# A change to a kernel

A Trainium2 kernel in raw Bass. Each change is traced through the code before it is run; then its result is given, and at the end why.

## The inputs

The reference program's inputs, by name, type and shape:

~~~text
x: float32 [4, 256, 128]
ctx_1024: float32 [4, 256, 128]
L0_attn_Wq: float32 [128, 128]
L0_attn_Wk: float32 [128, 128]
L0_attn_Wv: float32 [128, 128]
L0_attn_Wo: float32 [128, 128]
L0_xattn_W_kv: float32 [128, 256]
L0_xattn_W_q: float32 [128, 128]
L0_xattn_W_proj: float32 [128, 128]
L0_xattn_b_proj: float32 [128]
L0_ffn_gate_w: float32 [128, 8]
L0_ffn_w1: float32 [8, 128, 512]
L0_ffn_b1: float32 [8, 512]
L0_ffn_w2: float32 [8, 512, 128]
L0_ffn_b2: float32 [8, 128]
~~~

## The kernel

This version passes the check below.

~~~python
from contextlib import ExitStack
import concourse.bass as bass
from concourse import mybir
ALU = mybir.AluOpType
ACT = mybir.ActivationFunctionType
AX_X = mybir.AxisListType.X
F32 = mybir.dt.float32
BF16 = mybir.dt.bfloat16
U32 = mybir.dt.uint32
NB, S, D = 4, 256, 128
P = 128
NT = S // P
NH, HD = 16, 8
NG, GH = 4, 4
NE, TOPK, FF = 8, 2, 512
NC = FF // P
NPART = 3
ROWS = 96
MAXROW = 96
VW = 32
SCALE = float(HD) ** -0.5
EPS = 1e-5
UP_ALONE = 8
MASKED = -2.0 ** 100
FFN_HALVES = (-11, -3, 3, 10)
FFN_PACE = (2, 2, 2, 1)
LAG = 12
NJOB = 2 * NB
GRP_UNITS = (3, 4)
def plan():
    extra = {}
    def put(half, *step):
        extra.setdefault(half, []).append(step)
    start = [("ln_stats", 0, 0), ("ln_apply", 0, 0), ("ln_turn", 0, 0), ("ln_stats", 0, 1),
             ("ln_stats", 0, 2), ("ln_stats", 0, 3), ("ln_apply", 0, 1), ("init_stack", 0, 0), ("qk_self", 0, 0), ("ln_turn", 0, 1), ("constants", 0, 0), ("stack_write", 0, 0), ("stack_read", 0, 0),
             ("ln_apply", 0, 2), ("ln_apply", 0, 3), ("qk_self", 0, 1),
             ("ln_turn", 0, 2), ("ln_turn", 0, 3), ("ctx_turn", 1, 0), ("ctx_turn", 1, 1), ("ctx_turn", 1, 2),
             ("ctx_turn", 1, 3), ("init_v", 0, 0),
             ("init_stack", 0, 1), ("stack_write", 0, 1), ("stack_read", 0, 1), ("v_self", 0, 0), ("init_v", 0, 1)]
    for b in (2, 3):
        n = 8 * b - 16
        put(n + 1, "qk_self", 0, b)
        put(n + 7, "init_stack", 0, b)
        put(n + 9, "stack_write", 0, b)
        put(n + 11, "stack_read", 0, b)
        put(n + 13, "init_v", 0, b)
    for b in range(1, NB):
        put(8 * b + 1, "v_self", 0, b)
    for j in range(NJOB):
        s, b = divmod(j, NB)
        n = 2 * NG * j
        put(n + 2 * NG, "max_rows", s, b)
        m = n + LAG + 10
        put(m, "o_turn", s, b)
        put(m + 1, "o_back", s, b)
        put(m + 2, "o_proj", s, b)
        put(m + 2, "ln_stats", s + 1, b)
        put(m + 3, "ln_apply", s + 1, b)
        put(m + 4, "ln_turn", s + 1, b)
        if s == 0:
            put(m - 2, "k_cross", 1, b)
            put(m + 3, "stack_write_k", 1, b)
            put(m + 3, "v_cross", 1, b)
            put(m + 4, "stack_read_k", 1, b)
            put(m + 5, "q_cross", 1, b)
            put(m + 5, "stack_write", 1, b)
            put(m + 7, "stack_read", 1, b)
        else:
            put(m + 5, "route_mean", 2, b)
            put(m + 6, "route", 2, b)
            put(m + 7, "route_pick", 2, b)
    last = 2 * NG * NJOB + LAG
    for b, n in enumerate(FFN_HALVES):
        put(last + n, "moe_up", 0, b, 0)
        for q in range(1, 2 * TOPK):
            put(last + n + q * FFN_PACE[b] // 2, "moe_up", q // 2, b, q % 2)
            put(last + n + q * FFN_PACE[b] // 2, "moe_down", (q - 1) // 2, b, (q - 1) % 2)
        put(last + n + TOPK * FFN_PACE[b], "moe_down", TOPK - 1, b, 1)
        put(last + n + TOPK * FFN_PACE[b] + 1, "moe_out", 0, b)
    order = list(start)
    for half in range(last + 24):
        units = []
        for kind, m in (("scores_max", half), ("scores_exp", half - LAG)):
            n, h = divmod(m, 2)
            if 0 <= n < NJOB * NG:
                s, b = divmod(n // NG, NB)
                units += [(u - 2 * h, (kind, s, b, n % NG, u)) for u in range(2 * h, min(2 * h + 2, GRP_UNITS[s]))]
        order += [step for _, step in sorted(units, key=lambda unit: unit[0])]
        n, h = divmod(half - LAG - 2, 2)
        if 0 <= n < NJOB * NG:
            order.append(("values", *divmod(n // NG, NB), n % NG, h))
        order += extra.get(half, [])
    uses = {"ln_turn": 1, "qk_self": 2, "v_self": 1, "ctx_turn": 1, "k_cross": 1, "v_cross": 1, "q_cross": 1,
            "max_rows": 1, "o_turn": 2, "o_back": 1, "o_proj": 1, "route": 1}
    count, total, steps = [0, 0], 0, []
    a_unit = b_unit = 0
    norms = {}
    for kind, s, b, *g in order:
        misc = []
        for _ in range(uses.get(kind, 0)):
            bank = total % 2
            count[bank] += 1
            misc.append((bank, count[bank]))
            total += 1
        st = dict(kind=kind, s=s, b=b, g=g[0] if g else 0, u=g[1] if len(g) > 1 else 0, misc=misc, unit=0, norm=norms.get(kind, 0))
        if kind == "scores_max":
            st["unit"] = a_unit
            a_unit += 1
        if kind == "scores_exp":
            st["unit"] = b_unit
            b_unit += 1
        norms[kind] = norms.get(kind, 0) + 1
        steps.append(st)
    return steps, a_unit, b_unit
def a_units_until(job):
    return sum(NG * GRP_UNITS[j // NB] for j in range(job + 1))
def b_units_until(group):
    return sum(GRP_UNITS[n // (NG * NB)] for n in range(group + 1))
def build(nc, x, ctx_in, w_self, w_cross, b_proj, rope, gate_w, w1_biases, w2, out):
    steps, a_total, b_total = plan()
    use = {(st["kind"], st["s"], st["b"]): st["misc"] for st in steps if st["misc"]}
    scratch = nc.dram_tensor("scratch", [2, NB, 2, NPART, P, S], BF16).ap()
    with ExitStack() as ctx:
        def sb(name, shape, dt=F32):
            return ctx.enter_context(nc.sbuf_tensor(name, shape, dt))
        def sem(name):
            return ctx.enter_context(nc.semaphore(name))
        def sems(name, n=NB):
            return [sem(f"{name}{i}") for i in range(n)]
        res = sb("res", [P, NB, NT, D])
        ctx_tok = sb("ctx_tok", [P, NB, NT, D])
        wS = sb("wS", [P, 6, D])
        wC = sb("wC", [P, 4, D])
        gate_sb = sb("gate_sb", [P, NE])
        rope_sb = sb("rope_sb", [P, 2, S])
        bproj = sb("bproj", [P, D])
        ident = sb("ident", [P, P])
        ident16 = sb("ident16", [P, P], BF16)
        mask16 = sb("mask16", [P, GH, P], BF16)
        mask16T = sb("mask16T", [P, GH, P], BF16)
        ones = sb("ones", [P, P])
        neg_half = sb("neg_half", [P, NT])
        euler = sb("euler", [P, NE])
        stats = sb("stats", [P, NB, NT, 6])
        mv = sb("mv", [P, NB, NT, 2])
        rstd = sb("rstd", [P, NB, NT])
        xn = sb("xn", [P, NB, NT, D])
        xnT = sb("xnT", [P, NB, S])
        ctxT = sb("ctxT", [P, NB, S])
        rot = sb("rot", [P, 2, 2, 2, S])
        kc = sb("kc", [P, 2, S])
        parts = sb("parts", [P, NB, 2, NPART, S], BF16)
        stackQ = sb("stackQ", [MAXROW + 2, NB, NH, S], BF16)
        stackK = sb("stackK", [MAXROW + 2, NB, NH, S], BF16)
        V = sb("V", [P, NB, NT, NH, VW])
        negmax = sb("negmax", [P, NB, NH, NT])
        maxT = sb("maxT", [NT * NH, NB, 2, P], BF16)
        E = sb("E", [P, 3, GH, NT, S])
        oT = sb("oT", [P, 2, NG, S])
        rden = sb("rden", [P, 2, NT, NH])
        oN = sb("oN", [P, 2, NT, D])
        oNT = sb("oNT", [P, 2, S])
        seqsum = sb("seqsum", [P, NB, 1])
        small = sb("small", [P, NB, 8, NE])
        top_i = sb("top_i", [P, NB, NE], U32)
        b2row = sb("b2row", [1, NB, TOPK, D])
        NW = 4
        w1s = sb("w1s", [P, NW, FF + NC])
        w2s = sb("w2s", [P, NW, NC, D])
        hid = sb("hid", [P, 2, NC, S])
        psA = ctx.enter_context(nc.psum_tensor("psA", [P, 2, 512], F32))
        psB = ctx.enter_context(nc.psum_tensor("psB", [P, 2, 512], F32))
        psV = ctx.enter_context(nc.psum_tensor("psV", [P, 2, 512], F32))
        psM = ctx.enter_context(nc.psum_tensor("psM", [P, 2, 512], F32))
        def up_bank(q):
            if q < UP_ALONE:
                return psA[:, 0]
            return (psA[:, 0], psA[:, 1], psB[:, 0], psB[:, 1])[(q - UP_ALONE) % 4]
        def sum_bank(b):
            return psA[:, 1] if 2 * TOPK * b < UP_ALONE else psV[:, b % 2]
        x_in, ctx_loaded = sems("x_in"), sem("ctx_loaded")
        wS_in, wC_in, rope_in = sem("wS_in"), sem("wC_in"), sem("rope_in")
        gate_in, bproj_in = sem("gate_in"), sem("bproj_in")
        ones_set, ident_set, consts, stack_init, v_init = sem("ones_set"), sem("ident_set"), sem("consts"), sems("stack_init"), sem("v_init")
        misc_full, misc_taken = sems("misc_full", 2), sems("misc_taken", 2)
        var_ready, rstd_ready, xn_ready = sem("var_ready"), sem("rstd_ready"), sem("xn_ready")
        parts_self, parts_k, parts_q = sems("parts_self"), sems("parts_k"), sems("parts_q")
        scr_q, scr_k, part_written = sems("scr_q"), sems("scr_k"), sems("part_written", NB * NPART)
        q_in, k_in, maxrow_in = sems("q_in"), sems("k_in"), sems("maxrow_in")
        a_full, a_taken = sem("a_full"), sem("a_taken")
        b_full, b_taken = sem("b_full"), sem("b_taken")
        v_full, v_taken = sem("v_full"), sem("v_taken")
        oN_ready = sem("oN_ready")
        probs_ready = sem("probs_ready")
        seqrep, bias_added = sem("seqrep"), sem("bias_added")
        chosen, weights_ready = sem("chosen"), sem("weights_ready")
        b2_in, b2_scaled = sems("b2_in"), sem("b2_scaled")
        w1_in, w2_in, w2_scaled = sems("w1_in", NW), sems("w2_in", NW), sem("w2_scaled")
        up_full, gelu_done, down_done = sem("up_full"), sem("gelu_done"), sem("down_done")
        y_taken = sem("y_taken")
        stored = sem("stored")
        dve_own, pool_own, act_own = sem("dve_own"), sem("pool_own"), sem("act_own")
        block = ctx.enter_context(nc.Block())
        @block.sync
        def _(sp):
            for b in range(NB):
                sp.dma_start(res[:, b], x[b].rearrange("(t p) d -> p t d", p=P)).then_inc(x_in[b], 16)
                if b == 0:
                    sp.dma_start(wS[:, :, :], w_self).then_inc(wS_in, 16)
                    sp.dma_start(rope_sb[:, :, :], rope).then_inc(rope_in, 16)
            sp.dma_start(ctx_tok[:, :, :, :],
                         ctx_in.rearrange("b (t p) d -> p (b t) d", p=P)).then_inc(ctx_loaded, 16)
            sp.dma_start(wC[:, :, :], w_cross).then_inc(wC_in, 16)
            sp.dma_start(gate_sb[:, :], gate_w).then_inc(gate_in, 16)
            sp.dma_start(bproj[:, :], b_proj.partition_broadcast(P)).then_inc(bproj_in, 16)
            def write_parts(s, b, which, done):
                sp.dma_start(scratch[s, b, which].rearrange("i p t -> p i t"), parts[:, b, which]).then_inc(done, 16)
            def write_both(b, i):
                sp.dma_start(scratch[0, b, :, i].rearrange("w p t -> p w t"), parts[:, b, :, i]).then_inc(part_written[b * NPART + i], 16)
            def read_q(s, b, i):
                r = i * NPART * HD
                src = scratch[s, b, 0, i]
                thrice = bass.AP(src.tensor, src.offset, [[0, NPART], [NH * S, HD], [1, NH * S]])
                sp.dma_start(stackQ[r:r + NPART * HD, b], thrice).then_inc(q_in[b], 16)
            def read_k(s, b):
                for i in range(NPART):
                    r = i * NPART * HD
                    sp.dma_start(stackK[r:r + NPART * HD, b],
                                 scratch[s, b, 1].rearrange("i (d h) t -> (i d) h t", h=NH)).then_inc(k_in[b], 16)
            for st in steps:
                kind, s, b = st["kind"], st["s"], st["b"]
                if kind == "stack_write" and s == 0:
                    for i in range(NPART):
                        sp.wait_ge(parts_self[b], i + 1)
                        write_both(b, i)
                if kind == "stack_read" and s == 0:
                    sp.wait_ge(stack_init[b], 2)
                    for i in range(NPART - 1):
                        sp.wait_ge(part_written[b * NPART + i], 16)
                        read_q(s, b, i)
                    sp.wait_ge(part_written[b * NPART + NPART - 1], 16)
                    read_k(s, b)
                    read_q(s, b, NPART - 1)
                if kind == "stack_write_k":
                    sp.wait_ge(parts_k[b], NPART)
                    write_parts(s, b, 1, scr_k[b])
                if kind == "stack_read_k":
                    sp.wait_ge(b_full, b_units_until(NG * (b + 1) - 1))
                    sp.wait_ge(scr_k[b], 16)
                    read_k(s, b)
                if kind == "stack_write" and s == 1:
                    sp.wait_ge(parts_q[b], 1)
                    write_parts(s, b, 0, scr_q[b])
                if kind == "stack_read" and s == 1:
                    sp.wait_ge(scr_q[b], 16)
                    for i in range(NPART):
                        read_q(s, b, i)
                if kind == "max_rows":
                    sp.wait_ge(misc_taken[st["misc"][0][0]], st["misc"][0][1])
                    for i in range(2):
                        sp.dma_start(stackQ[MAXROW + i:MAXROW + i + 1, b].rearrange("o h (t q) -> o (h t) q", t=NT),
                                     maxT[:, b, i, :]).then_inc(maxrow_in[b], 16)
                if kind == "route_pick":
                    sp.wait_ge(chosen, b + 1)
                    for k in range(TOPK):
                        n = b * TOPK + k
                        e = sp.value_load(top_i[0:1, b, k:k + 1], min_val=0, max_val=NE - 1)
                        if n >= NW:
                            sp.wait_ge(down_done, 2 * (n - NW + 1))
                        sp.dma_start(w1s[:, n % NW, :],
                                     w1_biases[bass.ds(e, 1), 0:P].rearrange("e p f -> p (e f)")).then_inc(w1_in[n % NW], 16)
                        sp.dma_start(w2s[:, n % NW, :, :],
                                     w2[bass.ds(e, 1), 0:FF].rearrange("e (c p) d -> p (e c) d", p=P)).then_inc(w2_in[n % NW], 16)
                        sp.dma_start(b2row[:, b, k, :],
                                     w2[bass.ds(e, 1), FF:FF + 1].rearrange("e o d -> (e o) d")).then_inc(b2_in[b], 16)
                if kind == "moe_out":
                    sp.wait_ge(y_taken, b + 1)
                    sp.dma_start(out[b].rearrange("(t p) d -> p t d", p=P), res[:, b]).then_inc(stored, 16)
            sp.wait_ge(stored, 16 * NB)
        @block.gpsimd
        def _(pool):
            own = [0]
            def then(ins):
                own[0] += 1
                ins.then_inc(pool_own, 1)
                pool.wait_ge(pool_own, own[0])
            def split(src, dst, ready):
                pool.tensor_copy(dst[:, :, 0], src).then_inc(ready, 1)
                pool.wait_ge(ready, 1)
                then(pool.tensor_tensor(src, src, dst[:, :, 0], ALU.subtract))
                pool.tensor_copy(dst[:, :, 1], src).then_inc(ready, 1)
                pool.wait_ge(ready, 2)
                pool.tensor_tensor(dst[:, :, 2], src, dst[:, :, 1], ALU.subtract).then_inc(ready, 1)
            def constants():
                pool.memset(euler[:, :], 2.718281828459045).then_inc(consts, 1)
                then(pool.memset(ident16[:, :], 0.0))
                pool.affine_select(out=ident16[:, :], in_=ident16[:, :], compare_op=ALU.not_equal, fill=1.0, base=0,
                                   pattern=[[-1, P]], channel_multiplier=1).then_inc(consts, 1)
                for m, sign in ((mask16, 1), (mask16T, -1)):
                    then(pool.memset(m[:, :, :], 0.0))
                    pool.affine_select(out=m[:, :, :], in_=m[:, :, :], compare_op=ALU.is_ge, fill=MASKED, base=0,
                                       pattern=[[0, GH], [-sign, P]], channel_multiplier=sign).then_inc(consts, 1)
            pool.memset(ones[:, :], 1.0).then_inc(ones_set, 1)
            then(pool.memset(neg_half[:, :], -0.5))
            then(pool.memset(ident[:, :], 0.0))
            pool.affine_select(out=ident[:, :], in_=ident[:, :], compare_op=ALU.not_equal, fill=1.0, base=0,
                               pattern=[[-1, P]], channel_multiplier=1).then_inc(ident_set, 1)
            def init_v(b):
                then(pool.memset(V[:, b], 0.0))
                pool.memset(V[:, b, :, :, HD:HD + 1], 1.0).then_inc(v_init, 1)
                pool.wait_ge(v_init, b + 1)
            def init_stack(b):
                pool.memset(stackQ[0:ROWS, b].bitcast(F32), 0.0).then_inc(stack_init[b], 1)
                pool.memset(stackK[:, b].bitcast(F32), ONES16).then_inc(stack_init[b], 1)
            def rsqrt_var(n, b):
                pool.wait_ge(var_ready, n + 1)
                then(pool.tensor_scalar(rstd[:, b, :], mv[:, b, :, 1], EPS, None, ALU.add))
                pool.tensor_tensor(rstd[:, b, :], rstd[:, b, :], neg_half[:, :], ALU.pow).then_inc(rstd_ready, 1)
                pool.wait_ge(rstd_ready, n + 1)
            for st in steps:
                kind, s, b, g, misc = st["kind"], st["s"], st["b"], st["g"], st["misc"]
                if kind == "ln_stats":
                    rsqrt_var(st["norm"], b)
                if kind == "constants":
                    constants()
                if kind == "init_v":
                    init_v(b)
                if kind == "init_stack":
                    init_stack(b)
                if kind == "qk_self" and b >= 2:
                    for bank, k in misc:
                        pool.wait_ge(misc_taken[bank], k)
                    cs, sn = rot[:, b % 2, 0], rot[:, b % 2, 1]
                    then(pool.tensor_tensor(cs, cs, sn, ALU.add))
                    split(cs, parts[:, b], parts_self[b])
                if kind == "q_cross":
                    if b == 0:
                        pool.wait_ge(bproj_in, 16)
                    pool.wait_ge(xn_ready, NB + b + 1)
                    pool.tensor_tensor(res[:, b], res[:, b],
                                       bproj[:, :].rearrange("p (o d) -> p o d", o=1).to_broadcast([P, NT, D]),
                                       ALU.add).then_inc(bias_added, 1)
                if kind == "k_cross":
                    bank, k = misc[0]
                    pool.wait_ge(misc_taken[bank], k)
                    kk = kc[:, b % 2:b % 2 + 1]
                    split(kk, parts[:, b, 1:2], parts_k[b])
                if kind == "route":
                    bank, k = misc[0]
                    pool.wait_ge(misc_taken[bank], k)
                    pool.tensor_tensor(small[:, b, 1], euler[:, :], small[:, b, 0], ALU.pow).then_inc(probs_ready, 1)
                if kind == "moe_up" and s == 0 and g == 0:
                    pool.wait_ge(weights_ready, b + 1)
                    pool.wait_ge(b2_in[b], 16 * TOPK)
                    for k in range(TOPK):
                        pool.tensor_scalar(b2row[:, b, k], b2row[:, b, k], small[0:1, b, 6, k:k + 1], None,
                                           ALU.mult).then_inc(b2_scaled, 1)
        @block.vector
        def _(dve):
            own = [0]
            def then(ins):
                own[0] += 1
                ins.then_inc(dve_own, 1)
                dve.wait_ge(dve_own, own[0])
            def split(src, dst, ready):
                dve.tensor_copy(dst[:, :, 0], src).then_inc(ready, 1)
                dve.wait_ge(ready, 1)
                then(dve.tensor_tensor(src, src, dst[:, :, 0], ALU.subtract))
                dve.tensor_copy(dst[:, :, 1], src).then_inc(ready, 1)
                dve.wait_ge(ready, 2)
                dve.tensor_tensor(dst[:, :, 2], src, dst[:, :, 1], ALU.subtract).then_inc(ready, 1)
            for st in steps:
                kind, s, b, g, misc, unit = st["kind"], st["s"], st["b"], st["g"], st["misc"], st["unit"]
                job = s * NB + b
                if kind == "ln_stats":
                    if s == 0:
                        dve.wait_ge(x_in[b], 16)
                    for t in range(NT):
                        last = dve.bn_stats(stats[:, b, t, :], res[:, b, t, :])
                        if t == NT - 1:
                            then(last)
                    for t in range(NT):
                        last = dve.bn_aggr(mv[:, b, t, :], stats[:, b, t, :])
                    last.then_inc(var_ready, 1)
                if kind == "ln_apply":
                    dve.wait_ge(rstd_ready, st["norm"] + 1)
                    for t in range(NT):
                        last = dve.tensor_scalar(xn[:, b, t, :], res[:, b, t, :], mv[:, b, t, 0:1], rstd[:, b, t:t + 1],
                                                 ALU.subtract, ALU.mult)
                    last.then_inc(xn_ready, 1)
                if kind == "qk_self":
                    if b == 0:
                        dve.wait_ge(rope_in, 16)
                    for i, (bank, k) in enumerate(misc):
                        dve.wait_ge(misc_full[bank], k)
                        table = rope_sb[:, i:i + 1, :].to_broadcast([P, 2, S])
                        dve.tensor_tensor(rot[:, b % 2, i], psM[:, bank].rearrange("p (a t) -> p a t", a=2), table,
                                          ALU.mult).then_inc(misc_taken[bank], 1)
                    if b < 2:
                        for bank, k in misc:
                            dve.wait_ge(misc_taken[bank], k)
                        cs = rot[:, b % 2, 0]
                        then(dve.tensor_tensor(cs, cs, rot[:, b % 2, 1], ALU.add))
                        split(cs, parts[:, b], parts_self[b])
                if kind == "q_cross":
                    bank, k = misc[0]
                    dve.wait_ge(misc_full[bank], k)
                    qq, dst = rot[:, b % 2, 0, 0], parts[:, b, 0]
                    then(dve.tensor_copy(dst[:, 0], psM[:, bank, 0:S]))
                    dve.tensor_tensor(qq, psM[:, bank, 0:S], dst[:, 0], ALU.subtract).then_inc(misc_taken[bank], 1)
                    dve.wait_ge(misc_taken[bank], k)
                    then(dve.tensor_copy(dst[:, 1], qq))
                    dve.tensor_tensor(dst[:, 2], qq, dst[:, 1], ALU.subtract).then_inc(parts_q[b], 1)
                if kind == "scores_max":
                    u, bank = st["u"], unit % 2
                    dve.wait_ge(a_full, unit + 1)
                    if s == 0 and u == 0:
                        h, nh, t = g * GH, GH, 0
                    elif s == 0:
                        h, nh, t = g * GH + 2 * (u - 1), 2, 1
                    else:
                        h, nh, t = g * GH + 2 * (u % 2), 2, u // 2
                    dve.tensor_reduce(negmax[:, b, h:h + nh, t], psA[:, bank].rearrange("p (h k) -> p h k", h=nh),
                                      AX_X, ALU.max, negate=True).then_inc(a_taken, 1)
                if kind == "max_rows":
                    bank, k = misc[0]
                    dve.wait_ge(misc_full[bank], k)
                    if s == 1:
                        dve.wait_ge(maxrow_in[b], 32)
                    m = psM[0:NT * NH, bank, 0:P]
                    then(dve.tensor_copy(maxT[:, b, 0, :], m))
                    dve.tensor_tensor(maxT[:, b, 1, :], m, maxT[:, b, 0, :], ALU.subtract).then_inc(misc_taken[bank], 1)
                if kind == "o_turn":
                    for t, (bank, k) in enumerate(misc):
                        dve.wait_ge(misc_full[bank], k)
                        o = psM[:, bank].rearrange("p (h c) -> p h c", c=VW)
                        then(dve.reciprocal(rden[:, job % 2, t, :], o[:, :, HD]))
                        r = rden[:, job % 2, t, :].rearrange("p (h o) -> p h o", o=1).to_broadcast([P, NH, HD])
                        dve.tensor_tensor(oN[:, job % 2, t, :].rearrange("p (h c) -> p h c", c=HD), o[:, :, 0:HD], r,
                                          ALU.mult).then_inc(misc_taken[bank], 1)
                if kind == "o_proj":
                    bank, k = misc[0]
                    dve.wait_ge(misc_full[bank], k)
                    if s == 1:
                        dve.wait_ge(bias_added, b + 1)
                    y = psM[:, bank, 0:S].rearrange("p (t d) -> p t d", t=NT)
                    dve.tensor_tensor(res[:, b], res[:, b], y, ALU.add).then_inc(misc_taken[bank], 1)
                    dve.wait_ge(misc_taken[bank], k)
                if kind == "route_mean":
                    turned = use[("ln_turn", 2, b)][0]
                    dve.wait_ge(misc_taken[turned[0]], turned[1])
                    dve.tensor_scalar(xn[:, b, 0, :], ones[:, :], seqsum[:, b, 0:1], 1.0 / S, ALU.mult,
                                      ALU.mult).then_inc(seqrep, 1)
                if kind == "route":
                    bank, k = misc[0]
                    dve.wait_ge(misc_full[bank], k)
                    v = small[:, b]
                    then(dve.tensor_reduce(v[:, 3, 0:1], psM[:, bank, 0:NE], AX_X, ALU.max))
                    dve.tensor_scalar(v[:, 0], psM[:, bank, 0:NE], v[:, 3, 0:1], None,
                                      ALU.subtract).then_inc(misc_taken[bank], 1)
                if kind == "route_pick":
                    v = small[:, b]
                    dve.wait_ge(probs_ready, b + 1)
                    then(dve.max(v[:, 4], v[:, 1]))
                    dve.max_index(top_i[:, b, :], v[:, 4], v[:, 1]).then_inc(chosen, 1)
                    then(dve.tensor_tensor(v[:, 5, 0:1], v[:, 4, 0:1], v[:, 4, 1:2], ALU.add))
                    then(dve.reciprocal(v[:, 5, 1:2], v[:, 5, 0:1]))
                    dve.tensor_scalar(v[:, 6, 0:TOPK], v[:, 4, 0:TOPK], v[:, 5, 1:2], None,
                                      ALU.mult).then_inc(weights_ready, 1)
                    dve.wait_ge(weights_ready, b + 1)
                if kind == "moe_up" and g == 0:
                    n = b * TOPK + s
                    dve.wait_ge(w2_in[n % NW], 16 * (n // NW + 1))
                    dve.tensor_scalar(w2s[:, n % NW], w2s[:, n % NW], small[:, b, 6, s:s + 1], None,
                                      ALU.mult).then_inc(w2_scaled, 1)
                if kind == "moe_out":
                    dve.wait_ge(down_done, 2 * TOPK * (b + 1))
                    dve.tensor_tensor(res[:, b], res[:, b], sum_bank(b)[:, 0:S].rearrange("p (t d) -> p t d", t=NT),
                                      ALU.add).then_inc(y_taken, 1)
        @block.scalar
        def _(act):
            for st in steps:
                kind, s, b, g, misc, unit = st["kind"], st["s"], st["b"], st["g"], st["misc"], st["unit"]
                job = s * NB + b
                if kind == "ln_turn":
                    bank, k = misc[0]
                    act.wait_ge(misc_full[bank], k)
                    if s < 2:
                        act.activation(xnT[:, b, :], psM[:, bank, 0:S], ACT.Copy).then_inc(misc_taken[bank], 1)
                    else:
                        act.activation(xnT[:, b, :], psM[:, bank, 0:S], ACT.Copy,
                                       accum_out=seqsum[:, b, 0:1]).then_inc(misc_taken[bank], 1)
                if kind == "ctx_turn":
                    bank, k = misc[0]
                    act.wait_ge(misc_full[bank], k)
                    act.activation(ctxT[:, b, :], psM[:, bank, 0:S], ACT.Copy).then_inc(misc_taken[bank], 1)
                if kind in ("v_self", "v_cross"):
                    bank, k = misc[0]
                    act.wait_ge(misc_full[bank], k)
                    if kind == "v_self":
                        act.wait_ge(v_init, b + 1)
                    else:
                        act.wait_ge(v_full, NG * (b + 1))
                    act.activation(V[:, b, :, :, 0:HD],
                                   psM[:, bank, 0:S].rearrange("p (t h d) -> p t h d", t=NT, h=NH),
                                   ACT.Copy).then_inc(misc_taken[bank], 1)
                if kind == "k_cross":
                    bank, k = misc[0]
                    act.wait_ge(misc_full[bank], k)
                    if b >= 2:
                        act.wait_ge(parts_k[b - 2], NPART)
                    act.activation(kc[:, b % 2], psM[:, bank, 0:S], ACT.Copy).then_inc(misc_taken[bank], 1)
                if kind == "scores_exp":
                    grp = job * NG + g
                    u, bank = st["u"], unit % 2
                    if grp >= 3 and u == 0:
                        act.wait_ge(v_full, grp - 2)
                    act.wait_ge(b_full, unit + 1)
                    if s == 0 and u < 2:
                        dst = E[:, grp % 3, 2 * u:2 * u + 2, 0, :]
                    elif s == 0:
                        dst = E[:, grp % 3, :, 1, P:S]
                    else:
                        dst = E[:, grp % 3, 2 * (u % 2):2 * (u % 2) + 2, u // 2, :]
                    act.activation(dst, psB[:, bank].rearrange("p (h q) -> p h q", h=dst.shape[1]), ACT.Exp,
                                   scale=SCALE).then_inc(b_taken, 1)
                if kind == "values" and st["u"] == 1:
                    grp = job * NG + g
                    act.wait_ge(v_full, grp + 1)
                    if g == 0 and job >= 2:
                        for bank, k in use[("o_turn", *divmod(job - 2, NB))]:
                            act.wait_ge(misc_full[bank], k)
                    act.activation(oT[:, job % 2, g, :], psV[:, grp % 2, 0:S], ACT.Copy).then_inc(v_taken, 1)
                if kind == "o_back":
                    bank, k = misc[0]
                    act.wait_ge(misc_full[bank], k)
                    act.activation(oNT[:, job % 2, :], psM[:, bank, 0:S], ACT.Copy).then_inc(misc_taken[bank], 1)
                if kind == "moe_up":
                    n = b * TOPK + s
                    q = 2 * n + g
                    if q >= 4:
                        act.wait_ge(down_done, q - 3)
                    act.wait_ge(w1_in[n % NW], 16 * (n // NW + 1))
                    act.wait_ge(up_full, q + 1)
                    for c in range(2):
                        act.activation(hid[:, n % 2, 2 * g + c, :], up_bank(q)[:, c * S:(c + 1) * S], ACT.Gelu,
                                       bias=w1s[:, n % NW, FF + 2 * g + c:FF + 2 * g + c + 1]).then_inc(gelu_done, 1)
        @block.tensor
        def _(pe):
            def misc_free(bank, k):
                if k > 1:
                    pe.wait_ge(misc_taken[bank], k - 1)
            def taken(kind, s, b):
                for bank, k in use[(kind, s, b)]:
                    pe.wait_ge(misc_taken[bank], k)
            def turn(src, bank):
                for t in range(NT):
                    last = pe.transpose(psM[:, bank, t * P:(t + 1) * P], src[:, t, :], ident[:, :])
                return last
            for st in steps:
                kind, s, b, g, misc, unit = st["kind"], st["s"], st["b"], st["g"], st["misc"], st["unit"]
                job = s * NB + b
                for bank, k in misc[:1]:
                    misc_free(bank, k)
                bank, k = misc[0] if misc else (0, 0)
                if kind == "ln_turn":
                    if s == 0 and b == 0:
                        pe.wait_ge(ident_set, 1)
                    pe.wait_ge(xn_ready, st["norm"] + 1)
                    turn(xn[:, b], bank).then_inc(misc_full[bank], 1)
                if kind == "qk_self":
                    if b == 0:
                        pe.wait_ge(wS_in, 16)
                    taken("ln_turn", 0, b)
                    for i, (bank, k) in enumerate(misc):
                        misc_free(bank, k)
                        for a in range(2):
                            last = pe.matmul(psM[:, bank, a * S:(a + 1) * S], wS[:, 2 * i + a, :], xnT[:, b, :],
                                             start=True, stop=True)
                        last.then_inc(misc_full[bank], 1)
                if kind == "v_self":
                    for t in range(NT):
                        last = pe.matmul(psM[:, bank, t * P:(t + 1) * P], xnT[:, b, t * P:(t + 1) * P], wS[:, 4, :],
                                         start=True, stop=True)
                    last.then_inc(misc_full[bank], 1)
                if kind == "ctx_turn":
                    if b == 0:
                        pe.wait_ge(ctx_loaded, 16)
                    turn(ctx_tok[:, b], bank).then_inc(misc_full[bank], 1)
                if kind == "k_cross":
                    if b == 0:
                        pe.wait_ge(wC_in, 16)
                    taken("ctx_turn", 1, b)
                    pe.matmul(psM[:, bank, 0:S], wC[:, 1, :], ctxT[:, b, :], start=True,
                              stop=True).then_inc(misc_full[bank], 1)
                if kind == "v_cross":
                    for t in range(NT):
                        last = pe.matmul(psM[:, bank, t * P:(t + 1) * P], ctxT[:, b, t * P:(t + 1) * P], wC[:, 2, :],
                                         start=True, stop=True)
                    last.then_inc(misc_full[bank], 1)
                if kind == "q_cross":
                    taken("ln_turn", 1, b)
                    pe.matmul(psM[:, bank, 0:S], wC[:, 0, :], xnT[:, b, :], start=True,
                              stop=True).then_inc(misc_full[bank], 1)
                if kind == "scores_max":
                    u, bank = st["u"], unit % 2
                    if unit == 0:
                        pe.wait_ge(consts, 4)
                    if g == 0 and u == 0:
                        pe.wait_ge(q_in[b], 16 * NPART * (s + 1))
                        pe.wait_ge(k_in[b], 16 * NPART * (s + 1))
                    if unit >= 2:
                        pe.wait_ge(a_taken, unit - 1)
                    if s == 0 and u == 0:
                        heads, t, keys = range(g * GH, (g + 1) * GH), 0, P
                    elif s == 0:
                        heads, t, keys = range(g * GH + 2 * (u - 1), g * GH + 2 * u), 1, S
                    else:
                        heads, t, keys = range(g * GH + 2 * (u % 2), g * GH + 2 * (u % 2) + 2), u // 2, S
                    for i, h in enumerate(heads):
                        last = pe.matmul(psA[:, bank, i * keys:(i + 1) * keys], stackQ[0:ROWS, b, h, t * P:(t + 1) * P],
                                         stackK[0:ROWS, b, h, 0:keys], start=(s == 1 or i == 0), stop=(s == 1),
                                         skip_group_check=True)
                    if s == 0:
                        blocks = psA[:, bank].rearrange("p (h k) -> p h k", h=len(heads))[:, :, keys - P:keys]
                        last = pe.matmul(blocks, ident16[:, :], mask16[:, 0:len(heads), :], start=False, stop=True,
                                         skip_group_check=True)
                    last.then_inc(a_full, 1)
                if kind == "max_rows":
                    pe.wait_ge(a_taken, a_units_until(job))
                    pe.transpose(psM[0:NT * NH, bank, 0:P], negmax[:, b], ident[:, :]).then_inc(misc_full[bank], 1)
                if kind == "scores_exp":
                    u, bank = st["u"], unit % 2
                    if g == 0 and u == 0:
                        pe.wait_ge(maxrow_in[b], 32 * (s + 1))
                    if unit >= 2:
                        pe.wait_ge(b_taken, unit - 1)
                    if s == 0 and u < 2:
                        heads, t, q0 = range(g * GH + 2 * u, g * GH + 2 * u + 2), 0, 0
                    elif s == 0:
                        heads, t, q0 = range(g * GH, (g + 1) * GH), 1, P
                    else:
                        heads, t, q0 = range(g * GH + 2 * (u % 2), g * GH + 2 * (u % 2) + 2), u // 2, 0
                    n = S - q0
                    for i, h in enumerate(heads):
                        last = pe.matmul(psB[:, bank, i * n:(i + 1) * n], stackK[:, b, h, t * P:(t + 1) * P],
                                         stackQ[:, b, h, q0:S], start=(s == 1 or i == 0), stop=(s == 1),
                                         skip_group_check=True)
                    if s == 0:
                        blocks = psB[:, bank].rearrange("p (h q) -> p h q", h=len(heads))[:, :, 0:P]
                        last = pe.matmul(blocks, ident16[:, :], mask16T[:, 0:len(heads), :], start=False, stop=True,
                                         skip_group_check=True)
                    last.then_inc(b_full, 1)
                if kind == "values":
                    grp, t = job * NG + g, st["u"]
                    if t == 0:
                        if grp >= 2:
                            pe.wait_ge(v_taken, grp - 1)
                        if g == 0:
                            taken("v_self" if s == 0 else "v_cross", s, b)
                        pe.wait_ge(b_taken, b_units_until(grp))
                    q0 = P if s == 0 and t == 1 else 0
                    for i in range(GH):
                        last = pe.matmul(psV[i * VW:(i + 1) * VW, grp % 2, q0:S], V[:, b, t, g * GH + i, :],
                                         E[:, grp % 3, i, t, q0:S], start=(t == 0), stop=(t == 1),
                                         skip_group_check=True, tile_position=(0, i * VW))
                    if t == 1:
                        last.then_inc(v_full, 1)
                if kind == "o_turn":
                    pe.wait_ge(v_taken, NG * (job + 1))
                    for t, (bank, k) in enumerate(misc):
                        misc_free(bank, k)
                        for i in range(NG):
                            last = pe.transpose(psM[:, bank, i * P:(i + 1) * P], oT[:, job % 2, i, t * P:(t + 1) * P],
                                                ident[:, :])
                        last.then_inc(misc_full[bank], 1)
                if kind == "o_back":
                    taken("o_turn", s, b)
                    turn(oN[:, job % 2], bank).then_inc(misc_full[bank], 1)
                if kind == "o_proj":
                    taken("o_back", s, b)
                    w = wS[:, 5, :] if s == 0 else wC[:, 3, :]
                    for t in range(NT):
                        last = pe.matmul(psM[:, bank, t * P:(t + 1) * P], oNT[:, job % 2, t * P:(t + 1) * P], w,
                                         start=True, stop=True)
                    last.then_inc(misc_full[bank], 1)
                if kind == "route":
                    if b == 0:
                        pe.wait_ge(gate_in, 16)
                    pe.wait_ge(seqrep, b + 1)
                    pe.matmul(psM[:, bank, 0:NE], xn[:, b, 0, :], gate_sb[:, :], start=True,
                              stop=True).then_inc(misc_full[bank], 1)
                if kind == "moe_up":
                    n = b * TOPK + s
                    q = 2 * n + g
                    if q == 0:
                        taken("ln_turn", 2, b)
                        pe.wait_ge(a_taken, a_total)
                    elif q <= UP_ALONE:
                        pe.wait_ge(gelu_done, 2 * q)
                    elif q == UP_ALONE + 1:
                        pe.wait_ge(y_taken, UP_ALONE // (2 * TOPK))
                    elif q < UP_ALONE + 4:
                        pe.wait_ge(b_taken, b_total)
                    else:
                        pe.wait_ge(gelu_done, 2 * (q - 3))
                    if s == 0 and g == 0 and b > 0:
                        taken("ln_turn", 2, b)
                    pe.wait_ge(w1_in[n % NW], 16 * (n // NW + 1))
                    for c in range(2):
                        last = pe.matmul(up_bank(q)[:, c * S:(c + 1) * S],
                                         w1s[:, n % NW, (2 * g + c) * P:(2 * g + c + 1) * P], xnT[:, b, :],
                                         start=True, stop=True)
                    last.then_inc(up_full, 1)
                if kind == "moe_down":
                    n = b * TOPK + s
                    q = 2 * n + g
                    y = sum_bank(b)
                    if s == 0 and g == 0:
                        if 2 * TOPK * b < UP_ALONE:
                            if b > 0:
                                pe.wait_ge(y_taken, b)
                        else:
                            pe.wait_ge(v_taken, NJOB * NG)
                        pe.wait_ge(b2_scaled, TOPK * (b + 1))
                        for t in range(NT):
                            for k in range(TOPK):
                                pe.matmul(y[:, t * P:(t + 1) * P], ones[0:1, :], b2row[:, b, k, :],
                                          start=(t == 0 and k == 0), stop=False, skip_group_check=True)
                    pe.wait_ge(w2_scaled, n + 1)
                    for c in range(2 * g, 2 * g + 2):
                        pe.wait_ge(gelu_done, NC * n + c + 1)
                        for t in range(NT):
                            last = pe.matmul(y[:, t * P:(t + 1) * P], hid[:, n % 2, c, t * P:(t + 1) * P],
                                             w2s[:, n % NW, c, :], start=False,
                                             stop=(s == TOPK - 1 and c == NC - 1), skip_group_check=True)
                    last.then_inc(down_done, 1)
ONES16 = 1.0 + 0x3F80 * 2.0 ** -23
def kernel(x, ctx_1024, L0_attn_Wq, L0_attn_Wk, L0_attn_Wv, L0_attn_Wo, L0_xattn_W_kv, L0_xattn_W_q,
           L0_xattn_W_proj, L0_xattn_b_proj, L0_ffn_gate_w, L0_ffn_w1, L0_ffn_b1, L0_ffn_w2, L0_ffn_b2):
    import numpy as np
    import concourse.bacc as bacc
    from concourse.bass_utils import run_bass_kernel_spmd as run
    by_dim = np.arange(NH * HD).reshape(NH, HD).T.reshape(-1)
    turned = np.roll(np.arange(NH * HD).reshape(NH, HD), HD // 2, axis=1).T.reshape(-1)
    wq, wk = np.asarray(L0_attn_Wq), np.asarray(L0_attn_Wk)
    w_self = np.stack([wq[by_dim].T, wk[by_dim].T, wq[turned].T, wk[turned].T,
                       np.asarray(L0_attn_Wv).T, np.asarray(L0_attn_Wo).T], axis=1)
    kv = np.asarray(L0_xattn_W_kv)
    w_cross = np.stack([np.asarray(L0_xattn_W_q)[:, by_dim], kv[:, :D][:, by_dim], kv[:, D:],
                        np.asarray(L0_xattn_W_proj)], axis=1)
    freq = np.float32(1.0) / np.float32(10000.0) ** (np.arange(0, HD, 2, dtype=np.float32) / np.float32(HD))
    angle = np.outer(np.arange(S, dtype=np.float32), freq.astype(np.float32)).astype(np.float32)
    angle = np.concatenate([angle, angle], axis=1).T
    sign = np.where(np.arange(HD) < HD // 2, -1.0, 1.0).astype(np.float32)[:, None]
    rope = np.stack([np.repeat(np.cos(angle), NH, axis=0), np.repeat(np.sin(angle) * sign, NH, axis=0)], axis=1)
    b1_chunks = np.asarray(L0_ffn_b1).reshape(NE, NC, P).transpose(0, 2, 1)
    w1_biases = np.concatenate([np.asarray(L0_ffn_w1), b1_chunks], axis=2)
    w2_bias = np.concatenate([np.asarray(L0_ffn_w2), np.asarray(L0_ffn_b2)[:, None]], axis=1)
    arrays = {
        "x_dram": x, "ctx_dram": ctx_1024, "w_self_dram": w_self, "w_cross_dram": w_cross,
        "b_proj_dram": np.asarray(L0_xattn_b_proj), "rope_dram": rope.astype(np.float32), "gate_dram": L0_ffn_gate_w,
        "w1_dram": w1_biases, "w2_dram": w2_bias,
    }
    arrays = {k: np.ascontiguousarray(v) for k, v in arrays.items()}
    nc = bacc.Bacc("TRN2", target_bir_lowering=False, num_devices=1)
    args = [nc.dram_tensor(k, v.shape, mybir.dt.from_np(v.dtype), kind="ExternalInput").ap() for k, v in arrays.items()]
    out = nc.dram_tensor("out_dram", (NB, S, D), F32, kind="ExternalOutput").ap()
    build(nc, *args, out)
    r = run(nc, [arrays], core_ids=[0])
    return r.results[0]["out_dram"]
~~~

## The check

Each version is built for the chip and then run in the instruction-level simulator with its race detector on. The run must end, and the outputs must be finite and agree with the reference within bounds. A version can fail by a data race, a semaphore race, a deadlock, NaN or inf, wrong values, a read of memory that it has not written, or a refusal by the build. The simulator fills memory that was never written with NaN and refuses most reads of bytes that still belong to an earlier tile. The race detector takes semaphore waits and drains, with what follows from them, as order. Queue order serves between TensorE's matmuls and transposes, except in the row-tile case below; on another engine it does not order a compute instruction's write after an earlier compute instruction's read, whatever the distance. It also counts as data races, when nothing orders them, two engines on one PSUM bank and 32-partition quadrant, reads included; two matmuls from different row tiles of one tiling mode into one bank and quadrant; and two Pool instructions in which different Q7 cores both read or both write the same 16 partitions, the cores being counted from each operand's start partition. A wait on an engine's compute instruction covers its earlier compute instructions. Most reads of SBUF or PSUM bytes last written under another tensor's name are refused, padding included.

## Change 1, to the kernel above

~~~diff
--- before.py
+++ after.py
@@ -20,10 +20,11 @@
 VW = 32
 SCALE = float(HD) ** -0.5
 EPS = 1e-5
-UP_ALONE = 8
+UP_EARLY = 8
 MASKED = -2.0 ** 100
-FFN_HALVES = (-11, -3, 3, 10)
-FFN_PACE = (2, 2, 2, 1)
+FFN_STEPS = ((-11, "u0"), (-10, "u1"), (-9, "u2"), (-8, "u3"), (-4, "u4"), (-3, "u5"), (-2, "u6"), (-1, "u7"),
+             (0, "g0 g1"), (1, "g2 g3"), (2, "d0 d1 g4 g5"), (3, "d2 d3 g6 g7"), (4, "d4 d5"), (5, "u8 d6 d7"),
+             (6, "u9 u10 d8"), (7, "u11 d9"), (8, "d10"), (9, "d11"), (10, "u12 u13 d12 u14 d13 u15 d14 d15"))
 LAG = 12
 NJOB = 2 * NB
 GRP_UNITS = (3, 4)
@@ -70,13 +71,14 @@
             put(m + 6, "route", 2, b)
             put(m + 7, "route_pick", 2, b)
     last = 2 * NG * NJOB + LAG
-    for b, n in enumerate(FFN_HALVES):
-        put(last + n, "moe_up", 0, b, 0)
-        for q in range(1, 2 * TOPK):
-            put(last + n + q * FFN_PACE[b] // 2, "moe_up", q // 2, b, q % 2)
-            put(last + n + q * FFN_PACE[b] // 2, "moe_down", (q - 1) // 2, b, (q - 1) % 2)
-        put(last + n + TOPK * FFN_PACE[b], "moe_down", TOPK - 1, b, 1)
-        put(last + n + TOPK * FFN_PACE[b] + 1, "moe_out", 0, b)
+    for half, names in FFN_STEPS:
+        for name in names.split():
+            q = int(name[1:])
+            b, r = divmod(q, 2 * TOPK)
+            kind = {"u": "moe_up", "g": "moe_gelu", "d": "moe_down"}[name[0]]
+            put(last + half, kind, r // 2, b, r % 2)
+            if kind == "moe_down" and r == 2 * TOPK - 1:
+                put(last + half, "moe_out", 0, b)
     order = list(start)
     for half in range(last + 24):
         units = []
@@ -164,20 +166,21 @@
         small = sb("small", [P, NB, 8, NE])
         top_i = sb("top_i", [P, NB, NE], U32)
         b2row = sb("b2row", [1, NB, TOPK, D])
-        NW = 4
+        NW = 6
+        NHID = 4
         w1s = sb("w1s", [P, NW, FF + NC])
         w2s = sb("w2s", [P, NW, NC, D])
-        hid = sb("hid", [P, 2, NC, S])
+        hid = sb("hid", [P, NHID, NC, S])
         psA = ctx.enter_context(nc.psum_tensor("psA", [P, 2, 512], F32))
         psB = ctx.enter_context(nc.psum_tensor("psB", [P, 2, 512], F32))
         psV = ctx.enter_context(nc.psum_tensor("psV", [P, 2, 512], F32))
         psM = ctx.enter_context(nc.psum_tensor("psM", [P, 2, 512], F32))
         def up_bank(q):
-            if q < UP_ALONE:
-                return psA[:, 0]
-            return (psA[:, 0], psA[:, 1], psB[:, 0], psB[:, 1])[(q - UP_ALONE) % 4]
+            if q < UP_EARLY:
+                return psA[:, q % 2]
+            return (psA[:, 0], psA[:, 1], psB[:, 0], psB[:, 1])[(q - UP_EARLY) % 4]
         def sum_bank(b):
-            return psA[:, 1] if 2 * TOPK * b < UP_ALONE else psV[:, b % 2]
+            return psV[:, b % 2]
         x_in, ctx_loaded = sems("x_in"), sem("ctx_loaded")
         wS_in, wC_in, rope_in = sem("wS_in"), sem("wC_in"), sem("rope_in")
         gate_in, bproj_in = sem("gate_in"), sem("bproj_in")
@@ -197,7 +200,7 @@
         b2_in, b2_scaled = sems("b2_in"), sem("b2_scaled")
         w1_in, w2_in, w2_scaled = sems("w1_in", NW), sems("w2_in", NW), sem("w2_scaled")
         up_full, gelu_done, down_done = sem("up_full"), sem("gelu_done"), sem("down_done")
-        y_taken = sem("y_taken")
+        up_taken, y_taken = sem("up_taken"), sem("y_taken")
         stored = sem("stored")
         dve_own, pool_own, act_own = sem("dve_own"), sem("pool_own"), sem("act_own")
         block = ctx.enter_context(nc.Block())
@@ -473,6 +476,12 @@
                     dve.wait_ge(w2_in[n % NW], 16 * (n // NW + 1))
                     dve.tensor_scalar(w2s[:, n % NW], w2s[:, n % NW], small[:, b, 6, s:s + 1], None,
                                       ALU.mult).then_inc(w2_scaled, 1)
+                if kind == "moe_up" and 2 * (b * TOPK + s) + g < UP_EARLY:
+                    n = b * TOPK + s
+                    q = 2 * n + g
+                    dve.wait_ge(up_full, q + 1)
+                    dve.tensor_copy(hid[:, n % NHID, 2 * g:2 * g + 2, :],
+                                    up_bank(q).rearrange("p (c t) -> p c t", c=2)).then_inc(up_taken, 1)
                 if kind == "moe_out":
                     dve.wait_ge(down_done, 2 * TOPK * (b + 1))
                     dve.tensor_tensor(res[:, b], res[:, b], sum_bank(b)[:, 0:S].rearrange("p (t d) -> p t d", t=NT),
@@ -535,15 +544,21 @@
                     bank, k = misc[0]
                     act.wait_ge(misc_full[bank], k)
                     act.activation(oNT[:, job % 2, :], psM[:, bank, 0:S], ACT.Copy).then_inc(misc_taken[bank], 1)
-                if kind == "moe_up":
+                if kind in ("moe_up", "moe_gelu"):
                     n = b * TOPK + s
                     q = 2 * n + g
-                    if q >= 4:
-                        act.wait_ge(down_done, q - 3)
+                    h = hid[:, n % NHID]
                     act.wait_ge(w1_in[n % NW], 16 * (n // NW + 1))
-                    act.wait_ge(up_full, q + 1)
+                    if kind == "moe_gelu":
+                        act.wait_ge(up_taken, q + 1)
+                    elif q >= UP_EARLY:
+                        act.wait_ge(up_full, q + 1)
+                        act.wait_ge(down_done, q - 2 * NHID + 1)
                     for c in range(2):
-                        act.activation(hid[:, n % 2, 2 * g + c, :], up_bank(q)[:, c * S:(c + 1) * S], ACT.Gelu,
+                        if kind == "moe_up" and q < UP_EARLY:
+                            break
+                        src = h[:, 2 * g + c, :] if kind == "moe_gelu" else up_bank(q)[:, c * S:(c + 1) * S]
+                        act.activation(h[:, 2 * g + c, :], src, ACT.Gelu,
                                        bias=w1s[:, n % NW, FF + 2 * g + c:FF + 2 * g + c + 1]).then_inc(gelu_done, 1)
         @block.tensor
         def _(pe):
@@ -696,13 +711,11 @@
                     if q == 0:
                         taken("ln_turn", 2, b)
                         pe.wait_ge(a_taken, a_total)
-                    elif q <= UP_ALONE:
-                        pe.wait_ge(gelu_done, 2 * q)
-                    elif q == UP_ALONE + 1:
-                        pe.wait_ge(y_taken, UP_ALONE // (2 * TOPK))
-                    elif q < UP_ALONE + 4:
+                    elif 2 <= q < UP_EARLY + 2:
+                        pe.wait_ge(up_taken, q - 1)
+                    elif UP_EARLY + 2 <= q < UP_EARLY + 4:
                         pe.wait_ge(b_taken, b_total)
-                    else:
+                    elif q >= UP_EARLY + 4:
                         pe.wait_ge(gelu_done, 2 * (q - 3))
                     if s == 0 and g == 0 and b > 0:
                         taken("ln_turn", 2, b)
@@ -717,11 +730,10 @@
                     q = 2 * n + g
                     y = sum_bank(b)
                     if s == 0 and g == 0:
-                        if 2 * TOPK * b < UP_ALONE:
-                            if b > 0:
-                                pe.wait_ge(y_taken, b)
+                        if b < 2:
+                            pe.wait_ge(v_taken, NJOB * NG - 1 + b)
                         else:
-                            pe.wait_ge(v_taken, NJOB * NG)
+                            pe.wait_ge(y_taken, b - 1)
                         pe.wait_ge(b2_scaled, TOPK * (b + 1))
                         for t in range(NT):
                             for k in range(TOPK):
~~~

### Trace

1. The hunks in order.
   - Constants: `UP_ALONE` becomes `UP_EARLY`; `FFN_STEPS` replaces `FFN_HALVES` and `FFN_PACE`.
   - `plan()`: emits moe_up, the new kind moe_gelu, moe_down and moe_out.
   - Buffers: `NW` goes 4 to 6 (w1s, w2s and their semaphores); `hid` goes from 2 slots to `NHID = 4`; `up_bank` and `sum_bank` are remapped over psA, psB and psV.
   - Semaphores: new `up_taken`.
   - Vector: new copy from psA to hid for q below 8.
   - Scalar: moe_gelu runs Gelu in place on hid; the late moe_up keeps PSUM as its source.
   - Tensor: the waits before moe_up and before the first moe_down change.

2. Plan order. `last = 64 + 12 = 76`. u0 sits at half 65. Batch 0's route_pick belongs to job 4: n = 32, m = 54, so half 61. Batch 1: m = 62, half 69, and u4 is at 72. Batch 2: m = 70, half 77, and u8 is at 81. Batch 3: m = 78, half 85, and u12 is at 86. Each pick precedes its first moe_up on every queue. The final scores_exp is at half 75 and the final values step at 77, while d0 is at 78. `range(last + 24)` reaches all of these. The plan loses no step.

3. Early up banks. `return psA[:, q % 2]` alternates. q=0 waits `a_taken, a_total`, so both psA banks have been read by the maxima. q=1 takes bank 1 behind the same wait. q=2 waits `up_taken` 1 (q=0's copy), q=7 waits 6, q=8 waits 7 (q=6 was bank 0), and q=9 waits 8 (q=7 was bank 1). Does a copy overlap a matmul in one bank? Only opposite banks overlap, so that is ordered.

4. Late up banks. q=10 and q=11 use psB and wait `b_taken, b_total`. q=12 waits `gelu_done` 18. Gelus are issued g0 to g7 and then u8, two increments each, so 18 means q=8 has been drained from psA bank 0. q=15 waits 24, which covers q=11 in psB bank 1. The counts close.

5. Early hid writes. Vector waits `up_full, q + 1` and writes `hid[:, n % NHID, 2 * g:2 * g + 2, :]`, 512 fp32, with n = 0..3, so each slot is fresh. Scalar waits `up_taken, q + 1` and reads those bytes before overwriting them elementwise at the same addresses. An SBUF fp32 source is legal for ScalarE, and a PSUM source is legal for VectorE. No NaN read arises here.

6. Late hid writes. q=8 has n=4, slot 0, chunks 0 and 1. It waits `down_done, q - 2 * NHID + 1` = 1, and d0 is the reader of exactly those chunks. q=9 waits 2; q=15 waits 8, which is d7. moe_down n waits `gelu_done, NC * n + c + 1`: d0 asks for 1 and 2, d8 asks for 17 and 18. Only ScalarE increments it, and the engine's queue is strict FIFO by the Trainium skill's PSUM page, so the thresholds name the right gelus.

7. Sum banks. b=0 uses psV bank 0 and waits `v_taken` 31, which covers group 30, the last in bank 0. b=1 waits 32, covering group 31. b=2 waits `y_taken` 1 and b=3 waits 2. The first bias matmul alone has start, and no second group shares the bank while one is open. d4 comes after d3, so the groups do not interleave. This holds.

8. Weight slots. n=6 (batch 3) refills slot 0 after `down_done` 2, meaning d0 and d1, and n=7 after 4. Those downs sit at halves 78 and 79, ahead of the half-85 fetch, and d0 depends on nothing from batch 3's fetch. The matmul reads of w1s precede the downs through gelu_done, and the gelu bias reads precede them too. No cycle appears. `w1_in` for n=6 needs 16*(6//6+1) = 32, correct for a second load.

9. Space. Growth is w1s 2 × 2064 = 4128, w2s 2 × 2048 = 4096 and hid 2 × 4096 = 8192, together 16416 bytes per partition. This needs a total, since the stacks are large. Does it still fit?
   - res 4096, ctx_tok 4096, wS 3072, wC 2048, gate 32, rope 2048, bproj 512: 15904.
   - ident 512, ident16 256, masks 2048, ones 512, neg_half 8, euler 32: running 19272.
   - stats 192, mv 64, rstd 32: 19560. xn, xnT, ctxT 12288: 31848.
   - rot 8192, kc 2048, parts 12288: 54376.
   - stackQ 4·16·256·2 = 32768 and stackK the same: 119912. They name 98 partitions, but the bytes are reserved on all.
   - V 16384: 136296. negmax 512, maxT 2048: 138856.
   - E 3·4·2·256·4 = 24576: 163432. oT 8192: 171624.
   - rden 256, oN 2048, oNT 2048: 175976. seqsum 16, small 1024, top_i 128: 177144. b2row 4096: 181240.
   - Before: w1s 8256, w2s 8192, hid 8192 give 205880.
   - After: w1s 12384, w2s 12288, hid 16384 give 222296.

10. The limit. The Trainium skill's SBUF page gives 224 KiB active per partition on trn2, less 16 KiB for the DMA-descriptor scratch, about 208 KiB usable, that is 212992 bytes. The old total of 205880 lies 7112 below it, consistent with a passing build. The new total of 222296 lies 9304 above it. Could buffers share bytes? Every `sb(...)` enters the one `ExitStack` and none leaves before the end, so all are live together. Could the scratch be unreserved because no DMA is issued from gpsimd? The page describes it as the software ring's carveout, and no line of `bacc.Bacc("TRN2", target_bir_lowering=False, num_devices=1)` asks for it to be dropped. Without the carveout the sum would fit under 229376, which is the only way past.

11. Weighing. The synchronisation of the new schedule closes in steps 3 to 8; its riskiest access, the late Gelu into a reused hid slot, is ordered by `act.wait_ge(down_done, q - 2 * NHID + 1)`. The space excess is met first, at allocation, whatever the schedule. The forecast is a refusal by the build for lack of SBUF space.

Verdict before the run: the build refuses it (chance of passing: 12 in 100).

### Result

The version was refused by the build.

~~~text
AssertionError: ran out of SBUF while allocating tensor hid (dt.float32[128, 4, 4, 256]); need 16384B, have 6880B (base=222464, top=229344)
  line 781, in kernel: build(nc, *args, out)
  line 173, in build: hid = sb("hid", [P, NHID, NC, S])
  line 127, in sb: return ctx.enter_context(nc.sbuf_tensor(name, shape, dt))
~~~

## Trying a fix

Steps 9 and 10 found it: hid needs 16384 bytes, 6880 remain above base 222464. Three slots can live in V[:, 0] to V[:, 2], dead before their copies, keeping NW and NHID. Separately, moe_down still reads `hid[:, n % 2, c`, the wrong slot for n = 2; mended too.

~~~diff
--- before.py
+++ after.py
@@ -171,5 +171,10 @@
         w1s = sb("w1s", [P, NW, FF + NC])
         w2s = sb("w2s", [P, NW, NC, D])
-        hid = sb("hid", [P, NHID, NC, S])
+        hid = sb("hid", [P, NC, S])
+        def hid_slot(n):
+            i = n % NHID
+            if i == NHID - 1:
+                return hid[:, :, :]
+            return V[:, i].rearrange("p t (u h) c -> p (t u) (h c)", u=NC // NT)
         psA = ctx.enter_context(nc.psum_tensor("psA", [P, 2, 512], F32))
         psB = ctx.enter_context(nc.psum_tensor("psB", [P, 2, 512], F32))
@@ -481,5 +486,5 @@
                     q = 2 * n + g
                     dve.wait_ge(up_full, q + 1)
-                    dve.tensor_copy(hid[:, n % NHID, 2 * g:2 * g + 2, :],
+                    dve.tensor_copy(hid_slot(n)[:, 2 * g:2 * g + 2, :],
                                     up_bank(q).rearrange("p (c t) -> p c t", c=2)).then_inc(up_taken, 1)
                 if kind == "moe_out":
@@ -548,5 +553,5 @@
                     n = b * TOPK + s
                     q = 2 * n + g
-                    h = hid[:, n % NHID]
+                    h = hid_slot(n)
                     act.wait_ge(w1_in[n % NW], 16 * (n // NW + 1))
                     if kind == "moe_gelu":
@@ -744,5 +749,5 @@
                         pe.wait_ge(gelu_done, NC * n + c + 1)
                         for t in range(NT):
-                            last = pe.matmul(y[:, t * P:(t + 1) * P], hid[:, n % 2, c, t * P:(t + 1) * P],
+                            last = pe.matmul(y[:, t * P:(t + 1) * P], hid_slot(n)[:, c, t * P:(t + 1) * P],
                                              w2s[:, n % NW, c, :], start=False,
                                              stop=(s == TOPK - 1 and c == NC - 1), skip_group_check=True)
~~~

hid now takes 4096 of the 6880 bytes. The last values steps on V[:, 0], V[:, 1] and V[:, 2] stand at halves 53, 61 and 69, before u0, u2 and u4 at 65, 67 and 72, so each copy's `up_full` wait covers those TensorE reads. Each V slice holds 1024 fp32, exactly one slot. Remaining risks are the regrouped view and an unseen fault in the new schedule; a pass is expected. Chance of passing: 85 in 100.

The patched version passed the check.

The pass confirms that the space now suffices and that the schedule runs with the patched slots; nothing was run on a chip. The patch cures the refusal without a new wait and keeps `NW = 6` and four slots. The slot correction in moe_down was not tested alone. The patch gives up one uniform `hid` tensor. `rot` (two slots) and `ctxT` (one) are another place to find the space, not tried here.

## Why change 1 failed

The rule is SBUF capacity per partition, and it comes from the message, with the Trainium skill's SBUF page behind it. All tensors stay live in one `ExitStack`, so their padded sizes add up. Before the change the same tensors asked for 16416 bytes less, which left about 6912 bytes under the top; that margin protected these lines.

The second rule is that a reader of a slotted buffer picks its slot as the writers do. `hid[:, n % 2, c, ...]` agreed with them while there were two slots. With four, moe_down would read slots 0 and 1 for n = 2 and 3, and again for n = 6 and 7, although the data lie in slots 2 and 3.

On a chip. The build refuses this version, so no program exists and nothing reaches a chip.

On a chip. The build refuses this version, so no program exists and nothing reaches a chip.

The trace in hindsight. Steps 9 and 10 decided it; the raw sum of 222296 is right, and the result settles step 10's carveout doubt: base 222464 less the 205912 raw bytes allocated before `hid` is 16552, which fits the 16384 bytes of scratch and 168 more. Step 10's 7112 and 9304 are right for the raw sums against 212992; with those 168 bytes and the top of 229344 they become about 6912 and 9504.

Step 6, "d0 is the reader of exactly those chunks": moe_down reads `hid[:, n % 2, ...]`, so d4 (n=2) reads slot 0, chunks 0 and 1, too, although its data lie in slot 2. That gives wrong values rather than a race: u8's Gelu also waits `up_full` 9, which u8's matmuls post after d4 in the TensorE queue. Step 11, "closes in steps 3 to 8", holds for the waits but left out which slot moe_down reads. The trace named no second fault and missed this one; the patched version does not have it.

To carry over. When a change enlarges slot counts, add up every live tensor against SBUF less the 16 KiB scratch, and check that each reader of the enlarged buffer uses the same slot modulus as its writers.
